# A change to a kernel

A Trainium2 kernel in raw Bass. Each change is traced through the code before it is run; then its result is given, and at the end why.

## The inputs

From the reference program:

~~~python
kernel_name = 'mk_gnn_resnorm_d4_gnn_r8_17ee26'
~~~

The reference program's inputs, by name, type and shape:

~~~text
x: float32 [6250, 64]
src: int32 [200000]
dst: int32 [200000]
edge_attr_32: float32 [200000, 32]
edge_attr_4: float32 [200000, 4]
edge_type_33: int32 [200000]
edge_type_64: int32 [200000]
L0_gnn_w1: float32 [32, 32]
L0_gnn_b1: float32 [32]
L0_gnn_w2: float32 [32, 1024]
L0_gnn_b2: float32 [1024]
L1_gnn_weight: float32 [8, 64, 64]
L1_gnn_w_comp: float32 [64, 8]
L1_gnn_loop_weight: float32 [64, 64]
L1_gnn_bias: float32 [64]
L2_gnn_weight: float32 [64, 64]
L2_gnn_bias: float32 [64]
L3_gnn_relation_emb: float32 [32, 64]
~~~

## The kernel

This version passes the check below. Parts that the changes do not touch are left out, as marked.

~~~python
from contextlib import ExitStack
import concourse.bass as bass
from concourse import mybir
ALU = mybir.AluOpType
ACT = mybir.ActivationFunctionType
F32 = mybir.dt.float32
I32 = mybir.dt.int32
U32 = mybir.dt.uint32
BF16 = mybir.dt.bfloat16
AX = mybir.AxisListType.X
P = 128
N, D, E = 6250, 64, 200000
NC = (N + P - 1) // P
NPAD = NC * P
LAST = N - (NC - 1) * P
EP = P
ET = 1600
EPAD = EP * ET - E
PAD_NODE = (NC + 1) * P
GS = 2 * P
BG = 8
BT = 2 * BG
NG = -(-(E + NC * (GS - 1)) // GS)
NB = -(-NG // BG)
NB += NB % 2
NG = NB * BG
NT = NG * 2
SLOTS = NG * GS
DUMP = dict(base=SLOTS + 1 - E, channel_multiplier=ET, allow_small_or_imprecise_dtypes=True)
MUL, HID, SH, NBAS, NREL1 = 16, 32, 4, 8, 64
NREL3 = 32
HP = 3 * HID
RA = HP + 16
R_SH, R_SRC, R_LANE, R_COEF = HP, HP + 4, HP + 5, HP + 8
RB = 4
TW = 104
T_REL, T_SQ, T_ALPHA, T_P2, T_S, T_NORM, T_USED = 64, 96, 97, 98, 99, 100, 101
# ... lines 38 to 43 stand in the diff
CBITS = (NC - 1).bit_length()
PACK = 24 // CBITS
SEED = 2
class Chain:
    def __init__(self, eng, sem):
        self.eng, self.sem, self.n = eng, sem, 0
    def step(self, ins):
        self.n += 1
        ins.then_inc(self.sem, 1)
    def sync(self):
        self.eng.wait_ge(self.sem, self.n)
    def do(self, ins):
        self.step(ins)
        self.sync()
    def restart(self):
        self.eng.sem_clear(self.sem)
        self.n = 0
def hold(eng, turn, sem, val):
    eng.wait_ge(sem, val)
    eng.sem_inc(turn, 1)
def alloc(nc, ctx):
    def sb(name, shape, dt=F32):
        return ctx.enter_context(nc.sbuf_tensor(name, shape, dt))
    def ps(name, shape, dt=F32):
        return ctx.enter_context(nc.psum_tensor(name, shape, dt))
    def sem(name):
        return ctx.enter_context(nc.semaphore(name))
    return sb, ps, sem
def rank_phase(nc, g, x, src, dst, rec_a, rec_b):
    with ExitStack() as ctx:
        sb, ps, sem = alloc(nc, ctx)
        raw = [sb(f"raw{k}", [EP, ET], I32) for k in range(2)]
        high_i = sb("high_i", [EP, ET], I32)
        high = sb("high", [EP, ET])
        mask = sb("mask", [EP, ET])
        run = sb("run", [EP, ET])
        ones = g["ones_et"]
        acc = sb("acc", [EP, ET])
        count = sb("count", [EP, NC])
        offs = sb("offs", [EP, NC])
        gi = sb("gi", [NC, 2], I32)
        gcol = sb("gcol", [NC, 2])
        g256 = sb("g256", [NC, P])
        gidx = g["gidx"]
        maps = sb("maps", [1, NG])
        cmp = sb("cmp", [NC, NG])
        fill = sb("fill", [P, 13 * RA])
# ... lines 91 to 119 left out
        def _(sp):
# ... lines 121 to 131 left out
            with sp.Fori(0, m_a) as m:
                sp.dma_start(ra[:, bass.ds(m, 1), :], fill[:, :]).then_inc(filled, 16)
            with sp.Fori(0, m_b) as m:
                sp.dma_start(rb[:, bass.ds(m, 1), :], fill_b[:, :]).then_inc(filled, 16)
# ... lines 136 to 150 left out
        def _(dve):
# ... lines 152 to 170 left out
            for k in range(1):
                with dve.Fori(0, NC) as c:
                    ch.do(dve.tensor_scalar(mask[:, :], high[:, :], g["row"][0:EP, bass.ds(c, 1)], 0.0, ALU.is_equal, ALU.add,
                                            accum_out=count[:, bass.ds(c, 1)]))
# ... lines 175 to 200 left out
                with dve.Fori(0, NC) as c:
                    ch.do(dve.tensor_scalar(mask[:, :], high[:, :], g["row"][0:EP, bass.ds(c, 1)], None, ALU.is_equal))
                    ch.do(dve.tensor_tensor_scan(run[:, :], ones[:, :], mask[:, :], offs[:, bass.ds(c, 1)], ALU.mult, ALU.add))
# ... lines 204 to 208 left out
        sb, _, sem = alloc(nc, ctx)
# ... lines 210 to 232 left out
def scatter_phase(nc, g, ea_t, ea4, type64, w1, b1, w_comp, rec_a):
    with ExitStack() as ctx:
        sb, ps, sem = alloc(nc, ctx)
        C = 16
        NBLK = ET // C
        W = C * EP
# ... lines 239 to 244 left out
        kinds = [sb(f"kinds{q}", [K_ALL, W]) for q in range(2)]
        t64 = [sb(f"t64_{q}", [NREL1, W], I32) for q in range(2)]
# ... lines 247 to 271 left out
        ready, chain_s, typed, hots, edges_done, deg_done, acted, split, turn = again
# ... lines 273 to 275 left out
        def _(sp):
# ... lines 277 to 280 left out
            with sp.Fori(0, NBLK // 2) as it:
                for q in range(2):
                    b = it * 2 + q
                    sp.wait_ge(edges_done, b + 1)
                    sp.dma_start(kinds[q][NREL1:K_ONE, :], ea_t[:, bass.ds(b * W, W)]).then_inc(in_loaded[q], 16)
                    sp.dma_start(t64[q][:, :], type64[:, bass.ds(b * W, W)].broadcast_to([NREL1, W])).then_inc(in_loaded[q], 16)
                    sp.wait_ge(sent[q], it * (16 * C) + 16)
                    sp.dma_start(rec[q][:, :, R_SH:R_SH + SH], ea4[:, bass.ds(b * C, C), :]).then_inc(sh_loaded[q], 16)
        @block.gpsimd
        def _(pool):
# ... lines 291 to 293 left out
            with pool.Fori(0, NBLK // 2) as it:
                for q in range(2):
# ... lines 296 to 299 left out
                    for j in range(C):
                        pool.indirect_dma_start(rec_a[:, :], bass.IndirectOffsetOnAxis(ap=slot[q][:, j:j + 1], axis=0),
# ... lines 302 to 362 left out
        def _(dve):
# ... lines 364 to 377 left out
            def count_node(c):
                ch.do(dve.tensor_scalar(mask[:, :], high[:, :], g["row"][0:EP, bass.ds(c, 1)], 0.0, ALU.is_equal, ALU.add,
                                        accum_out=count[:, bass.ds(c, 1)]))
            def order_node(c):
                ch.do(dve.tensor_scalar(mask[:, :], high[:, :], g["row"][0:EP, bass.ds(c, 1)], None, ALU.is_equal))
                ch.do(dve.tensor_tensor_scan(run[:, :], g["ones_et"][:, :], mask[:, :], offs[:, bass.ds(c, 1)], ALU.mult, ALU.add))
# ... lines 384 to 412 left out
            def blocks(it, first, beside):
                for q in range(2):
                    b = it * 2 + q
                    cols = bass.ds(b * C, C)
# ... lines 417 to 472 left out
        sb, ps, sem = alloc(nc, ctx)
# ... lines 474 to 514 left out
        sb, ps, sem = alloc(nc, ctx)
# ... lines 516 to 523 left out
        turn_done, copied, out_done, kept, turn = both
# ... lines 525 to 571 left out
def chunks(eng, gmap, word):
    v = eng.value_load(gmap[0:1, bass.ds(word, 1)], min_val=0, max_val=2 ** (CBITS * PACK) - 1)
    regs = [eng.to_reg((v >> (CBITS * f)) & (2 ** CBITS - 1)) for f in range(PACK)]
    return [eng.bass.s_assert_within(eng.snap(r), 0, NC - 1,
                                     skip_runtime_bounds_check_because="the map's entries are made with a minimum with NC - 1")
            for r in regs]
def add_groups(dve, ch, chunk, acc, part):
    for k, c in enumerate(chunk):
        at = acc[:, bass.ds(c, 1), :]
        ch.do(dve.tensor_tensor(at, at, part(k), ALU.add))
def product_phase(nc, g, x, w2, b2, rec_a, stage_b, rec_b, acc):
    with ExitStack() as ctx:
        sb, ps, sem = alloc(nc, ctx)
# ... lines 585 to 593 left out
        idx = [sb(f"l0_idx{q}", [P, BT], U32) for q in range(2)]
# ... lines 595 to 607 left out
        gathered = [sem(f"l0_gathered{q}") for q in range(2)]
        rcb_in, rcb_sent = [sem(f"rcb_in{q}") for q in range(2)], [sem(f"rcb_sent{q}") for q in range(2)]
        turned, kept, rad_done, tile_done, msg_done, sum_done, rec_used, w_done, turn, chain_s, pc, feat_done, w_split, w_stacked, added = (
            sem("l0_" + n) for n in ("turned", "kept", "rad_done", "tile_done", "msg_done", "sum_done",
                                     "rec_used", "w_done", "turn", "chain", "pool_chain", "feat_done", "w_split", "w_stacked", "added"))
# ... lines 613 to 616 left out
        def _(sp):
# ... lines 618 to 624 left out
            def load(it, q):
# ... lines 626 to 628 left out
                sp.dma_start(rec[q][:, :, :].rearrange("p (n k) r -> p n (k r)", k=2),
                             ra[:, bass.ds(b * BG, BG), :]).then_inc(rec_in[q], 16)
# ... lines 631 to 634 left out
            with sp.Fori(0, SB // 2 - 1) as it:
                for q in range(2):
                    load(it + 1, q)
                    sp.wait_ge(rcb_sent[q], it * (16 * BT) + 16 * BT)
                    sp.dma_start(rcb[q][:, :, :], stage_b[:, bass.ds((it * 2 + (q + 2)) * BT, BT), :]).then_inc(rcb_in[q], 16)
# ... lines 640 to 643 left out
        def _(pool):
            ch = Chain(pool, pc)
            def one(it, q, scattering):
                b = it * 2 + q
                hold(pool, turn, rec_in[q], it * 16 + 16)
                ch.step(pool.tensor_copy(idx[q][:, :], rec[q][:, :, R_SRC]))
                ch.step(pool.tensor_copy(g["src_a"][:, bass.ds(b * BT, BT)], rec[q][:, :, R_SRC]))
                ch.step(pool.tensor_copy(g["lane_a"][:, bass.ds(b * BT, BT)], rec[q][:, :, R_LANE]))
                ch.sync()
                for j in range(BT):
                    pool.indirect_dma_start(xg[q][:, j, :], None, x[:, :],
                                            bass.IndirectOffsetOnAxis(ap=idx[q][:, j:j + 1], axis=0)).then_inc(gathered[q], 16)
                hold(pool, turn, gathered[q], it * (16 * BT) + 16 * BT)
# ... lines 657 to 671 left out
                if scattering:
                    hold(pool, turn, rcb_in[q], it * 16 + 16)
                    for j in range(BT):
                        pool.indirect_dma_start(rec_b[:, :], bass.IndirectOffsetOnAxis(ap=rcb[q][:, j, 3:4].bitcast(U32), axis=0),
# ... lines 676 to 706 left out
        def _(pe):
# ... lines 708 to 712 left out
            Q = BT // 4
# ... lines 714 to 755 left out
        def _(dve):
# ... lines 757 to 804 left out
            def body(b, q, it, left):
# ... lines 806 to 810 left out
                    dve.sem_inc(tile_done, 1)
                    if j >= BT - BG // PACK:
                        chunk.extend(chunks(dve, g["map"][0], b * (BG // PACK) + (j - (BT - BG // PACK))))
                reduce(BT - 1, q, 0)
                ch.sync()
                sh1 = rec[q][:, :, R_SH + 1:R_SH + SH]
                m1 = msg[:, :, :].rearrange("p t (w i) -> p t w i", i=3)
                ch.step(dve.tensor_tensor(m1, bc(red[q][:, :, MUL:2 * MUL].unsqueeze(3), [P, BT, MUL, 3]),
                                          bc(sh1.unsqueeze(2), [P, BT, MUL, 3]), ALU.mult))
                ch.do(dve.tensor_tensor(red[q][:, :, 2 * MUL:3 * MUL], red[q][:, :, 2 * MUL:3 * MUL], red[q][:, :, 0:MUL], ALU.add))
                dve.sem_inc(rec_used, 1)
                dve.sem_inc(msg_done, 1)
                def add(k):
                    if k == 0:
                        dve.wait_ge(sum_done, b + 1 + SEED)
                    at = acc[:, bass.ds(chunk[k], 1), :]
                    ch.step(dve.tensor_tensor(at, at, p_sum[:, k:k + 1, :], ALU.add))
                if left:
                    first_tiles(b + 1, 1 - q, add)
                else:
                    for k in range(BG):
                        add(k)
                        ch.sync()
                ch.sync()
                dve.sem_inc(added, 1)
                ch.restart()
            first_tiles(0, 0)
            ch.sync()
            ch.restart()
            all_blocks(dve, NB, body)
            ch.do(dve.tensor_scalar(g["inv_out"][:, :], g["deg"][1][:, :], 1.0, None, ALU.max))
            ch.do(dve.reciprocal(g["inv_out"][:, :], g["inv_out"][:, :]))
def quad_blocks(eng, blocks, body):
    with eng.Fori(0, blocks // 4 - 1) as it:
        for u in range(4):
            body(it * 4 + u, u, it, 2)
    for u in range(4):
        body(blocks - 4 + u, u, blocks // 4 - 1, 1 if u < 3 else 0)
def relation_phase(nc, g, table, rec_a, z):
    with ExitStack() as ctx:
        sb, ps, sem = alloc(nc, ctx)
        idx = [sb(f"l1_idx{u}", [P, BT], U32) for u in range(4)]
        coef = [sb(f"coef{u}", [P, BT, NBAS]) for u in range(4)]
        hot = [sb(f"l1_hot{q}", [P, BT, P]) for q in range(2)]
        xg = [sb(f"l1_xg{u}", [P, BT, D]) for u in range(4)]
        outer = [sb(f"outer{k}", [P, 2, NBAS, D]) for k in range(3)]
        p_sum = [ps(f"l1_sum{k}", [P, NBAS * D]) for k in range(4)]
# ... lines 858 to 864 stand in the diff
        ctx.callback(clear_shared, nc, both)
        block = ctx.enter_context(nc.Block())
        ra = rec_a[0:SLOTS, :].rearrange("(n p k) r -> p n k r", p=P, k=2)
        @block.sync
        def _(sp):
            sp.sem_inc(coef_ready, 4)
            with sp.Fori(0, NB // 4) as it:
                for u in range(4):
                    b = it * 4 + u
                    sp.wait_ge(coef_ready, b + 1)
                    for k in range(2):
                        sp.dma_start(coef[u][:, :, :].rearrange("p (n k) r -> p n k r", k=2)[:, :, k, :],
                                     ra[:, bass.ds(b * BG, BG), k, R_COEF:RA]).then_inc(coef_in[u], 16)
        @block.scalar
        def _(act):
            act.activation(p_row[:, 0:P], g["row"][:, :], ACT.Copy).then_inc(row_ready, 1)
            with act.Fori(0, NB // 4) as it:
                for u in range(4):
                    b = it * 4 + u
                    hold(act, turn, coef_in[u], it * 32 + 32)
                    hold(act, turn, coef_used, b + 1)
                    act.activation(p_coef[u % 2][:, 0:BT * NBAS].rearrange("p (t n) -> p t n", n=NBAS), coef[u][:, :, :], ACT.Copy).then_inc(coef_ready, 1)
        @block.gpsimd
        def _(pool):
            with pool.Fori(0, NB // 4) as it:
# ... lines 890 to 899 stand in the diff
            with pe.Fori(0, NB // 2) as it:
                for q in range(2):
                    b = it * 2 + q
                    hold(pe, turn, hot_done, b + 1)
                    for k in range(BG):
                        hold(pe, turn, outer_done, b * BG + (k + 1))
                        hold(pe, turn, added, b * BG + (k + 1))
                        for j in range(2):
                            ins = pe.matmul(p_sum[k % 4][:, :], hot[q][:, 2 * k + j, :],
                                            outer[k % 3][:, j, :, :].rearrange("p b d -> p (b d)"), start=(j == 0), stop=(j == 1))
                        ins.then_inc(sum_done, 1)
        @block.vector
        def _(dve):
            ch = Chain(dve, chain_s)
            for u in range(4):
                dve.tensor_copy(idx[u][:, :], g["src_a"][:, u * BT:(u + 1) * BT]).then_inc(idx_ready, 1)
            ch.do(dve.memset(z[:, :, :], 0.0))
            ch.restart()
            dve.sem_inc(coef_used, SEED)
            dve.sem_inc(added, 4)
            dve.wait_ge(row_ready, 1)
            lane3 = bc(p_row[:, 0:P].unsqueeze(1), [P, BT, P])
            def hots(q, b):
                ch.do(dve.tensor_tensor(hot[q][:, :, :], lane3, bc(g["lane_a"][:, bass.ds(b * BT, BT)].unsqueeze(2), [P, BT, P]),
                                        ALU.is_equal))
                dve.sem_inc(hot_done, 1)
            def body(b, u, it, left):
                chunk = []
                def add(k):
# ... lines 929 to 935 stand in the diff
                    two = slice(2 * k, 2 * k + 2)
                    ch.step(dve.tensor_tensor(outer[k % 3][:, :, :, :], bc(pc[:, two, :].unsqueeze(3), [P, 2, NBAS, D]),
                                              bc(xg[u][:, two, :].unsqueeze(2), [P, 2, NBAS, D]), ALU.mult))
                    if k % PACK == 0:
                        chunk.extend(chunks(dve, g["map"][0], b * (BG // PACK) + k // PACK))
                    if k >= 2:
                        dve.wait_ge(chain_s, ch.n - 1)
                        add(k - 2)
                        dve.wait_ge(chain_s, ch.n - 1)
                    else:
                        ch.sync()
                    dve.sem_inc(outer_done, 1)
                    if k >= 3:
                        dve.sem_inc(added, 1)
                ch.sync()
                dve.sem_inc(coef_used, 1)
                if left == 2:
                    dve.tensor_copy(idx[u][:, :], g["src_a"][:, bass.ds((b + 4) * BT, BT)]).then_inc(idx_ready, 1)
                if left:
                    hots((u + 1) % 2, b + 1)
                for k in (BG - 2, BG - 1):
                    ch.sync()
                    add(k)
                ch.sync()
                dve.sem_inc(added, 3)
                ch.restart()
            hots(0, 0)
            ch.restart()
            quad_blocks(dve, NB, body)
def basis_phase(nc, g, x, loop_w, z, wt, acc):
    with ExitStack() as ctx:
        sb, ps, sem = alloc(nc, ctx)
        K = NBAS * D // P
        M = 7
        w = sb("basis_w", [P, K, D])
        w_loop = sb("loop_w", [D, D])
        turned = [sb(f"b_turned{q}", [P, K, P]) for q in range(2)]
        x_turned = [sb(f"b_x_turned{q}", [D, P]) for q in range(2)]
        p_turn = [ps(f"b_turn{q}", [P, K, P]) for q in range(2)]
        p_x = [ps(f"b_x_turn{q}", [D, 512]) for q in range(2)]
        p_out = [ps(f"b_out{q}", [P, 512]) for q in range(2)]
        loaded = sem("b_loaded")
        both = shared(g, ("turn_done", "copied", "out_done", "kept", "t_turn", "t_x_copied"))
        turn_done, copied, out_done, kept, turn, x_copied = both
        ctx.callback(clear_shared, nc, both)
        block = ctx.enter_context(nc.Block())
        @block.sync
# ... lines 983 to 996 left out
                    dve.tensor_copy(acc[:, m * M:(m + 1) * M, :], p_out[m % 2][:, 0:M * D].rearrange("p (k d) -> p k d", d=D)).then_inc(kept, 1)
            m = NC // M - 1
            dve.wait_ge(out_done, NC)
            dve.tensor_copy(acc[:, m * M:(m + 1) * M, :], p_out[m % 2][:, 0:M * D].rearrange("p (k d) -> p k d", d=D)).then_inc(kept, 1)
        @block.tensor
        def _(pe):
            def turns(i):
                if i >= 2:
                    hold(pe, turn, copied, i - 1)
                    hold(pe, turn, x_copied, i - 1)
                for k in range(K):
                    pe.transpose(p_turn[i % 2][:, k, :], z[:, i, k * P:(k + 1) * P], g["ident"][:, :])
                pe.transpose(p_x[i % 2][:, 0:P], x[:, i, :], g["ident"][:, :]).then_inc(turn_done, 1)
            turns(0)
            pe.wait_ge(loaded, 32)
            for i in range(NC):
                if i + 1 < NC:
                    turns(i + 1)
                hold(pe, turn, copied, i + 1)
                hold(pe, turn, x_copied, i + 1)
                if i % M == 0 and i >= 2 * M:
                    hold(pe, turn, kept, i // M - 1)
                at = p_out[i // M % 2][:, i % M * D:(i % M + 1) * D]
                for k in range(K):
                    pe.matmul(at, turned[i % 2][:, k, :], w[:, k, :], start=(k == 0), stop=False)
                pe.matmul(at, x_turned[i % 2][:, :], w_loop[:, :], start=False, stop=True).then_inc(out_done, 1)
        @block.scalar
        def _(act):
            for i in range(NC):
                hold(act, turn, turn_done, i + 1)
                if i >= 2:
                    hold(act, turn, out_done, i - 1)
                act.activation(turned[i % 2][:, :, :], p_turn[i % 2][:, :, :], ACT.Copy).then_inc(copied, 1)
def bias_phase(nc, g, bias, row, tag):
    with ExitStack() as ctx:
        _, _, sem = alloc(nc, ctx)
        done = sem("bias_in" + tag)
        block = ctx.enter_context(nc.Block())
        @block.sync
        def _(sp):
            sp.dma_start(row[:, :], bias.broadcast_to([P, D])).then_inc(done, 16)
            sp.wait_ge(done, 16)
def spread_phase(nc, g, table, acc):
    with ExitStack() as ctx:
        sb, ps, sem = alloc(nc, ctx)
        idx = [sb(f"l2_idx{u}", [P, BT], U32) for u in range(4)]
        hot = [sb(f"l2_hot{q}", [P, BT, P]) for q in range(2)]
# ... lines 1044 to 1050 stand in the diff
        block = ctx.enter_context(nc.Block())
        @block.scalar
        def _(act):
            act.activation(p_row[:, 0:P], g["row"][:, :], ACT.Copy).then_inc(row_ready, 1)
            for u in range(4):
                act.activation(idx[u][:, :], g["src_a"][:, u * BT:(u + 1) * BT], ACT.Copy).then_inc(idx_ready, 1)
            with act.Fori(0, NB // 4 - 1) as it:
                for u in range(4):
                    b = it * 4 + u
                    hold(act, turn, sum_done, b + 1)
                    act.activation(idx[u][:, :], g["src_a"][:, bass.ds((b + 4) * BT, BT)], ACT.Copy).then_inc(idx_ready, 1)
        @block.gpsimd
        def _(pool):
            with pool.Fori(0, NB // 4) as it:
# ... lines 1065 to 1081 stand in the diff
                                        stop=(j % 2 == 1))
                    ins.then_inc(sum_done, 1)
        @block.vector
        def _(dve):
            ch = Chain(dve, chain_s)
            ch.do(dve.memset(acc[:, :, :], 0.0))
            ch.restart()
            dve.sem_inc(added, SEED)
            dve.wait_ge(row_ready, 1)
            lane3 = bc(p_row[:, 0:P].unsqueeze(1), [P, BT, P])
            def hots(q, b):
                ch.do(dve.tensor_tensor(hot[q][:, :, :], lane3,
                                        bc(g["lane_a"][:, bass.ds(b * BT, BT)].unsqueeze(2), [P, BT, P]), ALU.is_equal))
                dve.sem_inc(hot_done, 1)
            def body(b, u, it, left):
                if left:
                    hots((u + 1) % 2, b + 1)
                chunk = [c for w in range(BG // PACK) for c in chunks(dve, g["map"][0], b * (BG // PACK) + w)]
                dve.wait_ge(sum_done, b + 1)
                add_groups(dve, ch, chunk, acc, lambda k: p_sum[u % 2][:, k:k + 1, :])
                ch.restart()
                dve.sem_inc(added, 1)
            hots(0, 0)
            ch.restart()
            quad_blocks(dve, NB, body)
def scale_phase(nc, g, h, table):
    with ExitStack() as ctx:
        _, _, sem = alloc(nc, ctx)
        stored = sem("sc_stored")
        both = shared(g, ("n_chain", "var_done", "root_done", "x_done"))
        chain_s, rooted, degreed, h_done = both
        ctx.callback(clear_shared, nc, both)
        block = ctx.enter_context(nc.Block())
        @block.vector
        def _(dve):
            ch = Chain(dve, chain_s)
            ch.do(dve.tensor_scalar(g["stat"][:, :], g["deg"][1][:, :], 1.0, None, ALU.add))
            dve.sem_inc(degreed, 1)
            dve.wait_ge(rooted, 1)
            ch.do(dve.reciprocal(g["dis"][:, :], g["stat"][:, :]))
            ch.do(dve.tensor_tensor(h[:, :, :], h[:, :, :], bc(g["dis"][:, :].unsqueeze(2), [P, NC, D]), ALU.mult))
            dve.sem_inc(h_done, 1)
        @block.scalar
        def _(act):
            act.wait_ge(degreed, 1)
            act.activation(g["stat"][:, :], g["stat"][:, :], ACT.Sqrt).then_inc(rooted, 1)
        @block.sync
# ... lines 1129 to 1134 left out
        _, _, sem = alloc(nc, ctx)
# ... lines 1136 to 1144 left out
        _, _, sem = alloc(nc, ctx)
# ... lines 1146 to 1153 left out
        sb, ps, sem = alloc(nc, ctx)
# ... lines 1155 to 1194 left out
        sb, ps, sem = alloc(nc, ctx)
# ... lines 1196 to 1246 left out
        sb, ps, sem = alloc(nc, ctx)
# ... lines 1248 to 1270 left out
            ch.sync()
            ch.do(dve.tensor_tensor(wrap[:, 0:1], wrap[:, 0:1], wrap[:, 1:2], ALU.add))
            ch.do(dve.tensor_tensor(lane_rel[:, :], wrap[:, 0:1], g["lane"][0:m, 0:1], ALU.add))
            ch.do(dve.tensor_copy(rel_parts[0:NREL3, :], rel_tab[:, :]))
            ch.do(dve.tensor_tensor(rest[:, :], rel_tab[:, :], rel_parts[0:NREL3, :], ALU.subtract))
            ch.do(dve.tensor_copy(part[0][:, :], rest[:, :]))
            ch.do(dve.tensor_tensor(part[1][:, :], rest[:, :], part[0][:, :], ALU.subtract))
            dve.sem_inc(split, 1)
            for k in range(2):
                dve.wait_ge(turned, k + 1)
                ch.do(dve.tensor_copy(stage[k][:, :, :], p_rows[k][:, :, :]))
                dve.sem_inc(staged, 1)
        @block.sync
        def _(sp):
            w = NT // list_i.shape[1]
            sp.dma_start(list_i, g["dst_b"][:, :].rearrange("p (b w) -> p b w", w=w)).then_inc(stored, 16)
            for k, name in enumerate(("lane_b", "rel_b")):
                sp.dma_start(list_e[:, :, k, :], g[name][:, :].rearrange("p (b w) -> p b w", w=w)).then_inc(stored, 16)
            sp.wait_ge(split, 1)
            for k in range(2):
                sp.dma_start(rel_parts[(k + 1) * NREL3:(k + 2) * NREL3, :], part[k][:, :]).then_inc(stored, 16)
            for k, rows in enumerate((rows_l, rows_r)):
                sp.wait_ge(staged, k + 1)
                sp.dma_start(rows.rearrange("o (c p e) -> (o p) c e", p=P, e=P), stage[k][:, :, :]).then_inc(stored, 16)
            sp.wait_ge(stored, 112)
def hop_phase(nc, g, parts, rel_parts, lane_rel, rows_l, rows_r, list_i, list_e, table, acc, tag):
    with ExitStack() as ctx:
        sb, ps, sem = alloc(nc, ctx)
        W, Q, H, N2 = HU * BT, HU * BT // 4, BT // 4, HU * BT // 2
        NW = NT // W
        SPAN = BT * P
        HP8 = BT // 2
        idx = [sb(f"h_idx{q}" + tag, [P, W], U32) for q in range(2)]
        ends = [sb(f"h_ends{q}" + tag, [P, 2, W], BF16) for q in range(2)]
        hot = [sb(f"h_hot{k}" + tag, [P, HP8, P]) for k in range(3)]
        rhot = sb("h_rhot" + tag, [P, W, NREL3], BF16)
        tg = [sb(f"tail{q}" + tag, [P, W, TW]) for q in range(2)]
        hg = sb("head" + tag, [P, W, T_PICK])
        rg = sb("rel" + tag, [P, W, D + 2])
        tr = sb("t_dot_r" + tag, [P, W])
        hot_t = [sb(f"hot_t{k}" + tag, [P, BT, P], BF16) for k in range(3)]
        rhot_t = [sb(f"rhot_t{k}" + tag, [3 * NREL3, BT, P], BF16) for k in range(3)]
        v2 = hot[2][:, :, :].rearrange("p t (a d) -> p (t a) d", d=D)
        sc = sb("sc" + tag, [P, 38, W])
        lanes = sb("h_lanes" + tag, [P, 3 * HP8])
        one = sb("h_one" + tag, [P, 1])
        p_head = [ps(f"h_head{k}" + tag, [P, 4, P]) for k in range(3)]
# ... lines 1318 to 1324 stand in the diff
        (hot_done, edge_hot, picked, taken, rel_taken, sum_done, tails_used, tails_read, ends_used, turn, row_ready, chain_s, asked, told,
         relu_done, added, scaled, away) = both[:18]
        rows_in, idx_in, ends_in = both[18:21], both[21:23], both[23:25]
        ctx.callback(clear_shared, nc, both)
        block = ctx.enter_context(nc.Block())
        @block.sync
        def _(sp):
            def lists(b, q):
                sp.dma_start(idx[q][:, :], list_i[:, bass.ds(b, 1), :].rearrange("p o w -> p (o w)")).then_inc(idx_in[q], 16)
            def edge_ends(b, q):
                sp.dma_start(ends[q][:, :, :].rearrange("p k w -> p (k w)"),
                             list_e[:, bass.ds(b, 1), :, :].rearrange("p o k w -> p (o k w)")).then_inc(ends_in[q], 16)
            def rows(b, u):
                h = u % 3
                hold(sp, turn, picked, b * Q + AHEAD + (0, H * 2 - Q, H * 3 - Q, H)[u])
                at = bass.ds((b * HU + u) * SPAN, SPAN)
                sp.dma_start(hot_t[h][:, :, :].rearrange("p t e -> p (t e)"),
                             rows_l[:, at].broadcast_to([P, SPAN])).then_inc(rows_in[h], 16)
                sp.dma_start(rhot_t[h][:, :, :].rearrange("p t e -> p (t e)"),
                             rows_r[:, at].broadcast_to([3 * NREL3, SPAN])).then_inc(rows_in[h], 16)
            def body(b, q, it, left):
                if left == 2:
                    hold(sp, turn, tails_read, b + 2)
                    lists(b + 2, q)
                if left:
                    rows(b + 1, 3)
                if left == 2:
                    rows(b + 2, 1)
                    hold(sp, turn, ends_used, b + 2)
                    edge_ends(b + 2, q)
                    rows(b + 2, 2)
                    rows(b + 2, 0)
            for b in range(2):
                lists(b, b)
                edge_ends(b, b)
                for u in (1, 2, 0):
                    rows(b, u)
                if b == 0:
                    rows(0, 3)
            all_blocks(sp, NW, body)
        @block.gpsimd
        def _(pool):
            with pool.Fori(0, NW // 2) as it:
                for q in range(2):
# ... lines 1369 to 1381 stand in the diff
                return chunks(pe, g["map"][1], b * (N2 // PACK) + u)
            def pick(b, k, chunk):
                u, i = k // H, k % H
                if k == 0 or k == 3 * H:
                    hold(pe, turn, hot_done, b * HU + (3 if k == 0 else 4))
                hold(pe, turn, taken, b * Q + (max(0, k - 2) + 1))
                for j in range(4):
                    for part in range(3):
                        pe.matmul(p_head[k % 3][:, j, 0:T_PICK], hot_t[u % 3][:, 4 * i + j, :],
                                  parts[:, bass.ds(chunk[k // 2][2 * (k % 2) + j // 2], 1), part, :], start=(part == 0), stop=(part == 2))
                hold(pe, turn, rel_taken, b * Q + (k + 1))
                for j in range(4):
                    ins = pe.matmul(p_rel[k % 2][:, j, 0:D + 2], rhot_t[u % 3][:, 4 * i + j, :], rel_parts[:, :], start=True, stop=True)
                ins.then_inc(picked, 1)
            def body(b, q, it, left):
                chunk = {w: words(b + 1, w) for w in range(2 * HU)} if left else {}
                for u in range(HU):
                    hold(pe, turn, added, b * HU + (u + 1))
                    hold(pe, turn, relu_done, b * HU + (u + 1))
                    for j in range(u * BT, u * BT + BT):
                        if j % HP8 == 0:
                            hold(pe, turn, edge_hot, b * (2 * HU) + (j // HP8 + 1))
                        ins = pe.matmul(p_sum[u % 2][:, j % BT // 2, :], hot[j // HP8 % 3][:, j % HP8, :], hg[:, j, 0:D],
                                        start=(j % 2 == 0), stop=(j % 2 == 1))
                        if j % HP8 == HP8 - 1:
                            ins.then_inc(sum_done, 1)
                    if left:
                        for k in range(2 * u, 2 * u + 2 if u < HU - 1 else Q):
                            pick(b + 1, k, chunk)
            pe.sem_inc(picked, AHEAD)
            first = {w: words(0, w) for w in range(2 * HU)}
            for k in range(Q):
                pick(0, k, first)
            all_blocks(pe, NW, body)
        NORM, T, INV, A1, A2, HV, VV = 0, 2, 4, 6, 8, 10, 14
        ROOTS_IN, ROOTS, SUB_IN, SUB, LOG_IN, LOG = 34, 36, 30, 31, 32, 33
        @block.scalar
        def _(act):
            def quads(b, which):
                for k in which:
                    hold(act, turn, picked, b * Q + (k + 1 + AHEAD))
                    act.activation(rg[:, 4 * k:4 * k + 4, :], p_rel[k % 2][:, :, 0:D + 2], ACT.Copy).then_inc(rel_taken, 1)
                    act.activation(hg[:, 4 * k:4 * k + 4, :], p_head[k % 3][:, :, 0:T_PICK], ACT.Copy).then_inc(taken, 1)
            def relations(u):
                for j in range(u * BT, u * BT + BT):
                    ins = act.activation(rg[:, j, 0:D], rg[:, j, 0:D], ACT.Copy, scale=sc[:, 19, j:j + 1])
                ins.then_inc(scaled, 1)
# ... lines 1429 to 1434 left out
            def body(b, q, it, left):
                hold(act, turn, asked, b * (5 + HU) + 1)
# ... lines 1437 to 1439 left out
                hold(act, turn, asked, b * (5 + HU) + 2)
                act.activation(sc[:, ROOTS:ROOTS + 2, :], sc[:, ROOTS_IN:ROOTS_IN + 2, :], ACT.Sqrt).then_inc(told, 1)
                hots(b, 2)
                hold(act, turn, asked, b * (5 + HU) + 3)
                act.activation(sc[:, SUB, :], sc[:, SUB_IN, :], ACT.Sqrt).then_inc(told, 1)
                hold(act, turn, asked, b * (5 + HU) + 4)
                act.activation(sc[:, LOG, :], sc[:, LOG_IN, :], ACT.Ln).then_inc(told, 1)
                hold(act, turn, asked, b * (5 + HU) + 5)
                relations(0)
                relations(1)
                for u in range(HU):
                    z = slice(u * BT, u * BT + BT)
                    hold(act, turn, asked, b * (5 + HU) + (6 + u))
# ... lines 1453 to 1455 left out
                    elif left:
# ... lines 1457 to 1459 left out
                if left:
                    quads(b + 1, range(2 * HU - 2, Q))
# ... lines 1462 to 1464 left out
            quads(0, range(Q))
            all_blocks(act, NW, body)
        @block.vector
        def _(dve):
            ch = Chain(dve, chain_s)
            ch.step(dve.memset(acc[:, :, :], 0.0))
            ch.step(dve.memset(one[:, :], 1.0))
            ch.sync()
            ch.restart()
            dve.sem_inc(tails_used, 2 * HU)
            dve.sem_inc(tails_read, 1)
            dve.sem_inc(ends_used, 1)
            dve.sem_inc(added, 2)
            dve.wait_ge(row_ready, 1)
            lane3 = bc(p_row[:, 0:P].unsqueeze(1), [P, HP8, P])
            rel3 = bc(p_row[:, 0:NREL3].unsqueeze(1), [P, W, NREL3])
            tt, ts, stt = dve.tensor_tensor, dve.tensor_scalar, dve.scalar_tensor_tensor
            MUL_, ADD, SUB_ = ALU.mult, ALU.add, ALU.subtract
            def unit(u):
                return slice(u * BT, u * BT + BT)
            def compares(b, u):
                h = u % 3
                dve.wait_ge(rows_in[h], (b * 2 + (u // 3 + 1)) * 32 if h == 0 else (b + 1) * 32)
                ch.step(ts(hot_t[h][:, :, :], hot_t[h][:, :, :], g["lane"][:, 0:1], None, ALU.is_equal))
                ch.step(ts(rhot_t[h][:, :, :], rhot_t[h][:, :, :], lane_rel[:, 0:1], None, ALU.is_equal))
                ch.sync()
                dve.sem_inc(hot_done, 1)
            def hots(q, b, m):
                z = slice(m * HP8, m * HP8 + HP8)
                dve.wait_ge(sum_done, b * (2 * HU) + (m - 2))
                apart(tt, hot[m % 3][:, :, :], lane3, bc(ends[q][:, 0, z].unsqueeze(2), [P, HP8, P]), ALU.is_equal)
            def relation_hots(q, it):
                dve.wait_ge(ends_in[q], it * 16 + 16)
                ch.do(tt(rhot[:, :, :], rel3, bc(ends[q][:, 1, :].unsqueeze(2), [P, W, NREL3]), ALU.is_equal))
            def apart(f, *a, **k):
                if ch.n > 1:
                    dve.wait_ge(chain_s, ch.n - 1)
                ch.step(f(*a, **k))
            def between(add, u):
                if add is None:
                    ch.sync()
                else:
                    add(u)
            def with_relation(vec, out, u, add, k):
                apart(tt, v2[:, :, 0:NREL3], vec[:, unit(u), T_REL:T_REL + NREL3], rhot[:, unit(u), :], MUL_)
                between(add, k)
                apart(dve.tensor_reduce, out[:, unit(u)], v2[:, :, 0:NREL3], AX, ADD)
# ... lines 1512 to 1518 stand in the diff
            def heads(q, b, add=None):
                t = tg[q]
                for u in range(HU):
                    z = unit(u)
                    mine = add if u in (1, 2) else None
                    k = 4 * (u - 1)
                    dve.wait_ge(taken, b * Q + ((u + 1) * H + 1))
                    if u == 1 and add is not None:
                        add(None)
                    with_relation(hg, sc[:, HV + 1, :], u, mine, k)
                    apart(tt, v2[:, :, :], hg[:, z, 0:D], t[:, z, 0:D], MUL_)
                    between(mine, k + 2)
                    apart(dve.tensor_reduce, sc[:, HV, z], v2[:, :, :], AX, ADD)
                    between(mine, k + 3)
                dve.wait_ge(rel_taken, b * Q + (Q + 2))
                ch.step(dve.tensor_copy(sc[:, NORM, :], t[:, :, T_NORM]))
                ch.step(dve.tensor_copy(sc[:, NORM + 1, :], rg[:, :, D + 1]))
                ch.step(dve.tensor_copy(sc[:, VV, :], t[:, :, T_SQ]))
                ch.step(dve.tensor_copy(sc[:, VV + 1, :], rg[:, :, D]))
                ch.step(dve.tensor_copy(lanes[:, :], ends[q][:, 0, 0:3 * HP8]))
                ch.sync()
            def body(b, q, it, left):
                h, t, r = hg, tg[q], rg
                def op(f):
                    for half in range(2):
                        z = slice(half * (W // 2), (half + 1) * (W // 2))
                        def S(i):
                            return sc[:, i, z]
                        def S2(i):
                            return sc[:, i:i + 2, z]
                        def E(c):
                            return h[:, z, c]
                        def B2(a):
                            return bc(a.unsqueeze(1), [P, 2, W // 2])
                        if ch.n > 1:
                            dve.wait_ge(chain_s, ch.n - 1)
                        ch.step(f(S, S2, E, B2, z))
                op(lambda S, S2, E, B2, z: dve.reciprocal(S2(INV), S2(NORM)))
                op(lambda S, S2, E, B2, z: ts(S(13), E(T_S), TINY, None, ALU.max))
                op(lambda S, S2, E, B2, z: dve.reciprocal(S(13), S(13)))
                op(lambda S, S2, E, B2, z: tt(S2(NORM), S2(NORM), B2(S(13)), MUL_))
                ch.sync()
                dve.sem_inc(asked, 1)
                if left:
                    compares(b + 1, 1)
                    compares(b + 1, 2)
                dve.wait_ge(told, b * 4 + 1)
# ... lines 1566 to 1674 left out
                def adder(u):
                    def add(k):
                        if k is None:
                            dve.wait_ge(sum_done, b * (2 * HU) + (2 * u + 2))
                            return
                        at = acc[:, bass.ds(chunk[u * BG + k], 1), :]
# ... lines 1681 to 1688 left out
                for u in range(HU):
# ... lines 1690 to 1705 left out
                    dve.wait_ge(scaled, b * HU + (u + 1))
# ... lines 1707 to 1741 left out
        sb, ps, sem = alloc(nc, ctx)
# ... lines 1743 to 1778 left out
        _, _, sem = alloc(nc, ctx)
# ... lines 1780 to 1787 left out
        _, _, sem = alloc(nc, ctx)
# ... lines 1789 to 1795 left out
def run(nc, x, src, dst, ea_t, ea4, type33, type64, w1, b1, w2, b2, wt, w_comp, loop_w, bias1, w_l2, bias2, rel_emb, out):
# ... lines 1797 to 1801 left out
    list_i = nc.dram_tensor("list_i", (P, NT // (HU * BT), HU * BT), U32, kind="Internal").ap()
    list_e = nc.dram_tensor("list_e", (P, NT // (HU * BT), 2, HU * BT), BF16, kind="Internal").ap()
# ... lines 1804 to 1807 left out
        sb, _, _ = alloc(nc, top)
# ... lines 1809 to 1922 left out
~~~

## The check

Each version is built for the chip and then run in the instruction-level simulator with its race detector on. The run must end, and the outputs must be finite and agree with the reference within bounds. A version can fail by a data race, a semaphore race, a deadlock, NaN or inf, wrong values, a read of memory that it has not written, or a refusal by the build. The simulator fills memory that was never written with NaN and refuses most reads of bytes that still belong to an earlier tile. The race detector takes semaphore waits and drains, with what follows from them, as order. Queue order serves between TensorE's matmuls and transposes, except in the row-tile case below; on another engine it does not order a compute instruction's write after an earlier compute instruction's read, whatever the distance. It also counts as data races, when nothing orders them, two engines on one PSUM bank and 32-partition quadrant, reads included; two matmuls from different row tiles of one tiling mode into one bank and quadrant; and two Pool instructions in which different Q7 cores both read or both write the same 16 partitions, the cores being counted from each operand's start partition. A wait on an engine's compute instruction covers its earlier compute instructions. Most reads of SBUF or PSUM bytes last written under another tensor's name are refused, padding included.

## Change 1, to the kernel above

~~~diff
--- before.py
+++ after.py
@@ -38,6 +38,7 @@
 T_PICK = T_S + 1
 HU = 4
 AHEAD = 16
+FOUR = 4
 LN_EPS = 1e-5
 TINY = 1e-15
 TANH_ONE = 7.99881172180175781
@@ -858,7 +859,7 @@
         p_coef = [ps(f"l1_pcoef{q}", [P, 512]) for q in range(2)]
         p_row = ps("l1_row", [P, 512])
         coef_in = [sem(f"coef_in{u}") for u in range(4)]
-        gathered = [sem(f"l1_gathered{u}") for u in range(4)]
+        gathered = [[sem(f"l1_gathered{u}_{k}") for k in range(2)] for u in range(2)]
         both = shared(g, ["h_" + n for n in ("row_ready", "coef_ready", "coef_used", "idx_ready", "hot_done", "outer_done", "sum_done",
                                              "turn", "chain", "added")])
         row_ready, coef_ready, coef_used, idx_ready, hot_done, outer_done, sum_done, turn, chain_s, added = both
@@ -890,10 +891,13 @@
                 for u in range(4):
                     hold(pool, turn, idx_ready, it * 4 + (u + 1))
                     for j in range(BT):
-                        if u and j == BT // 2:
-                            hold(pool, turn, gathered[u - 1], it * (16 * BT) + 16 * BT)
+                        k = j // FOUR
+                        if j % FOUR == 0 and k >= 2:
+                            hold(pool, turn, gathered[u % 2][k % 2], (it * 2 + u // 2) * (8 * BT) + (k // 2) * (16 * FOUR))
+                        elif j % FOUR == 0 and u:
+                            hold(pool, turn, gathered[(u - 1) % 2][k], (it * 2 + (u - 1) // 2) * (8 * BT) + 8 * BT)
                         pool.indirect_dma_start(xg[u][:, j, :], None, table[:, :],
-                                                bass.IndirectOffsetOnAxis(ap=idx[u][:, j:j + 1], axis=0)).then_inc(gathered[u], 16)
+                                                bass.IndirectOffsetOnAxis(ap=idx[u][:, j:j + 1], axis=0)).then_inc(gathered[u % 2][k % 2], 16)
         @block.tensor
         def _(pe):
             pe.sem_inc(sum_done, SEED)
@@ -929,7 +933,8 @@
                     dve.wait_ge(sum_done, b * BG + (k + 1 + SEED))
                     at = z[:, bass.ds(chunk[k], 1), :]
                     ch.step(dve.tensor_tensor(at, at, p_sum[k % 4][:, :].unsqueeze(1), ALU.add))
-                dve.wait_ge(gathered[u], it * (16 * BT) + 16 * BT)
+                for k in range(2):
+                    dve.wait_ge(gathered[u % 2][k], (it * 2 + u // 2) * (8 * BT) + 8 * BT)
                 dve.wait_ge(coef_ready, b + 5)
                 pc = p_coef[u % 2][:, 0:BT * NBAS].rearrange("p (t n) -> p t n", n=NBAS)
                 for k in range(BG):
@@ -1044,7 +1049,7 @@
         xg = [sb(f"l2_xg{u}", [P, BT, D]) for u in range(4)]
         p_sum = [ps(f"l2_sum{q}", [P, BG, D]) for q in range(2)]
         p_row = ps("l2_row", [P, 512])
-        gathered = [sem(f"l2_gathered{u}") for u in range(4)]
+        gathered = [[sem(f"l2_gathered{u}_{k}") for k in range(2)] for u in range(2)]
         both = shared(g, ["h_" + n for n in ("row_ready", "idx_ready", "hot_done", "sum_done", "added", "turn", "chain")])
         row_ready, idx_ready, hot_done, sum_done, added, turn, chain_s = both
         ctx.callback(clear_shared, nc, both)
@@ -1065,17 +1070,21 @@
                 for u in range(4):
                     hold(pool, turn, idx_ready, it * 4 + (u + 1))
                     for j in range(BT):
-                        if u and j == BT // 2:
-                            hold(pool, turn, gathered[u - 1], it * (16 * BT) + 16 * BT)
+                        k = j // FOUR
+                        if j % FOUR == 0 and k >= 2:
+                            hold(pool, turn, gathered[u % 2][k % 2], (it * 2 + u // 2) * (8 * BT) + (k // 2) * (16 * FOUR))
+                        elif j % FOUR == 0 and u:
+                            hold(pool, turn, gathered[(u - 1) % 2][k], (it * 2 + (u - 1) // 2) * (8 * BT) + 8 * BT)
                         pool.indirect_dma_start(xg[u][:, j, :], None, table[:, :],
-                                                bass.IndirectOffsetOnAxis(ap=idx[u][:, j:j + 1], axis=0)).then_inc(gathered[u], 16)
+                                                bass.IndirectOffsetOnAxis(ap=idx[u][:, j:j + 1], axis=0)).then_inc(gathered[u % 2][k % 2], 16)
         @block.tensor
         def _(pe):
             with pe.Fori(0, NB // 4) as it:
                 for u in range(4):
                     b = it * 4 + u
                     hold(pe, turn, hot_done, b + 1)
-                    hold(pe, turn, gathered[u], it * (16 * BT) + 16 * BT)
+                    for k in range(2):
+                        hold(pe, turn, gathered[u % 2][k], (it * 2 + u // 2) * (8 * BT) + 8 * BT)
                     hold(pe, turn, added, b + 1)
                     for j in range(BT):
                         ins = pe.matmul(p_sum[u % 2][:, j // 2, :], hot[u % 2][:, j, :], xg[u][:, j, :], start=(j % 2 == 0),
@@ -1318,7 +1327,7 @@
         p_rel = [ps(f"h_rel{k}" + tag, [P, 4, P]) for k in range(2)]
         p_sum = [ps(f"h_sum{k}" + tag, [P, BG, D]) for k in range(2)]
         p_row = ps("h_row" + tag, [P, 512])
-        gathered = [[sem(f"h_gathered{q}_{u}" + tag) for u in range(HU)] for q in range(2)]
+        gathered = [[sem(f"h_gathered{u}_{k}" + tag) for k in range(2)] for u in range(HU)]
         both = shared(g, ["h_" + n for n in ("hot_done", "edge_hot", "picked", "taken", "rel_taken", "sum_done", "tails_used", "tails_read", "ends_used",
                                              "turn", "row_ready", "chain", "asked", "told", "relu_done", "added", "scaled", "away",
                                              "rows_in0", "rows_in1", "rows_in2", "idx_in0", "idx_in1", "ends_in0", "ends_in1")])
@@ -1369,13 +1378,15 @@
                     b = it * 2 + q
                     hold(pool, turn, idx_in[q], it * 16 + 16)
                     for j in range(W):
-                        u = j // BT
+                        u, k = j // BT, j % BT // FOUR
                         if j % BT == 0:
                             hold(pool, turn, tails_used, b * HU + (u + 1))
-                        if u and j % BT == BT // 2:
-                            hold(pool, turn, gathered[q][u - 1], it * (16 * BT) + 16 * BT)
+                        if j % FOUR == 0 and k >= 2:
+                            hold(pool, turn, gathered[u][k % 2], b * (8 * BT) + (k // 2) * (16 * FOUR))
+                        elif j % FOUR == 0 and u:
+                            hold(pool, turn, gathered[u - 1][k], b * (8 * BT) + 8 * BT)
                         pool.indirect_dma_start(tg[q][:, j, :], None, table[:, :],
-                                                bass.IndirectOffsetOnAxis(ap=idx[q][:, j:j + 1], axis=0)).then_inc(gathered[q][u], 16)
+                                                bass.IndirectOffsetOnAxis(ap=idx[q][:, j:j + 1], axis=0)).then_inc(gathered[u][k % 2], 16)
         @block.tensor
         def _(pe):
             def words(b, u):
@@ -1512,7 +1523,8 @@
                 between(add, k + 1)
             def tails(q, it, add=None):
                 for u in range(HU):
-                    dve.wait_ge(gathered[q][u], it * (16 * BT) + 16 * BT)
+                    for k in range(2):
+                        dve.wait_ge(gathered[u][k], (it * 2 + q) * (8 * BT) + 8 * BT)
                     with_relation(tg[q], tr, u, add, 2 * u)
                 ch.sync()
                 dve.sem_inc(tails_read, 1)
~~~

### Trace

1. The hunks in order.
- `FOUR = 4` is a new constant, used as the group size of the gathers.
- relation_phase: `gathered` goes from 4 semaphores, one per u, to `gathered[u % 2][k % 2]`, still 4.
- relation_phase Pool: hold points move to j = 0, 4, 8, 12, and the increment goes to `gathered[u % 2][k % 2]`. `xg[u]` and `idx[u]` keep their indices.
- relation_phase DVE: one wait of 256 per trip becomes two waits of 128 per block of a parity.
- spread_phase: the same three edits, with PE as the waiting engine.
- hop_phase: `gathered[q][u]` becomes `gathered[u][k]`, 8 semaphores either way, with no split by q. Pool holds and the DVE waits in `tails` change to match.

2. Sizes. BG = 8, BT = 16, NC = 49. E + 49·255 = 212495, so the ceiling over 256 is 831, NB = 104, NT = 1664. W = 64, NW = 26. One block has 16 gathers in groups k = 0..3 of four, and each gather adds 16. Groups 0 and 2 go to column 0 and groups 1 and 3 to column 1, so each semaphore gains 128 = 8·BT per block. The final value in relation_phase is 52·128 = 6656, against 26·256 = 6656 before. In hop_phase it is 26·128 = 3328 either way. The semaphore count and range do not grow.

3. Can Pool hang on its own holds? At it = 0, u = 0, k = 2, the wait is `gathered[0][0] >= 64`, and group 0 has been issued. At k = 3 it is `gathered[0][1] >= 64`, and group 1 has been issued. At u = 1, k = 0 it is `gathered[0][0] >= 128`, fed by groups 0 and 2 of u = 0. At u = 3, k = 2, it is (0 + 1)·128 + 64 = 192 on `gathered[1][0]`: 128 from u = 1 plus 64 from its own group 0. Every target counts only gathers already issued, so there is no hang here.

4. Are the consumer targets right? DVE at it = 0, u = 2 waits for 1·128 + 128 = 256 on both of `gathered[0]`: u = 0 plus u = 2. At it = 25, u = 3: 51·128 + 128 = 6656, the final value. In `tails`, (it·2 + q) is b, and b = 25 gives 3328. The totals match.

5. Does sharing one semaphore between u and u + 2 keep the increments apart? A consumer wait for block b identifies its data only if block b + 2 cannot increment the semaphore before block b has landed. Three of the four hand-overs in relation_phase:
- u = 0 to u = 2: Pool at u = 1 has `elif j % FOUR == 0 and u:` and waits for both halves of u = 0. Closed.
- u = 1 to u = 3: the holds at u = 2 wait for u = 1. Closed.
- u = 2 to u = 0 of the next trip: the holds at u = 3 wait for u = 2. Closed.

6. The fourth is u = 3 to u = 1 of the next trip, at the edge it = 0 to it = 1. Block 3 issues groups 2 and 3 on `gathered[1][0]` and `gathered[1][1]`; both reach 256 when done. Pool's last holds in block 3 only ask for 192 on each, which covers groups 0 and 1. Then it = 1, u = 0: at k = 0 and k = 1 the condition `and u` is false, so there is no hold on `gathered[1]`. At k = 2 and k = 3 the holds are on `gathered[0]` for 2·128 + 64 = 320. At u = 1 the hold at k = 0 is on `gathered[0][0]` for 384. Then four gathers of block 5 add 64 to `gathered[1][0]`. Pool has never waited for that semaphore to reach 256.

7. Does another wait stop Pool there? Block 5 passes `hold(pool, turn, idx_ready, it * 4 + (u + 1))`, value 6. DVE gives 4 at the start, the fifth at the end of body 0 and the sixth at the end of body 1. So only body 1 is known to have ended, while DVE's wait for block 3 comes in body 3. The old semaphore was first reused four blocks later: block 7 needs idx_ready 8, which comes after body 3, hence after DVE's wait on block 3. With distance two, that protection no longer reaches.

8. Does the landing of block 4 prove that block 3 has landed? Pool waits on gathers issued later, on the same queue. The Trainium skill's page "DMA: Bandwidth & Descriptors" says that two DMAs through the same engine are not ordered on completion in general, and warns that where in-flight DMAs share a semaphore, a wait can pass before the earlier one has fully landed, because the later one's early engine completions fill the count. It does describe the semaphore write as strongly ordered within one SDMA engine, and SWDGE as posting from all 16 engines for any shape. If every gather put a share of data and its increment on each engine in order, a full 16 on a later gather would suggest that earlier ones had landed. The checker, however, orders by waits, and its "covers its earlier ones" rule is stated for an engine's instructions, not for asynchronous gathers. The hold on `gathered[0]` is therefore not a clear closure.

9. The numbers of the hole: DVE in body 3 waits for `gathered[1][0] >= 256`. Groups 0 and 2 of block 1 and group 0 of block 3 give 192. The last 64 may come from group 2 of block 3 or from group 0 of block 5. Different increments can meet the same wait, which is a semaphore race. The same holds for `gathered[1][1]` with group 1 of block 5, whose hold is again only on `gathered[0][1]`. The consequence, `xg[3]` being read while its gather is still writing, would be a data race that follows from it.

10. spread_phase repeats the pattern. PE in block 3 waits for 256 on `gathered[1][k]`. ACT's refills of idx depend on `sum_done` of b + 1, so block 5's idx needs only block 1's sums. The u = 0 exemption is the same.

11. hop_phase: `gathered[3]` of b = 0 is next used at b = 1, u = 3. Within b = 0 the second half of u = 3 is never held on. At b = 1 the u = 0 groups wait on `gathered[0]` only, and u = 1..3 wait on `gathered[0..2]` before the first gather of u = 3. `tails_used` for b = 1, u = 3 needs 8, and DVE seeds `2 * HU` = 8, so Pool may reach it before DVE has read anything. The wait `gathered[3][0] >= 128` for b = 0 can then be met by 64 from b = 1's group 0. This is the same hole; formerly the split by q, with `tails_used`, kept those uses apart.

12. Name and memory checks. `for k in range(2)` in the DVE body ends before `for k in range(BG)`, and `add(k)` takes its own parameter, so no closure is disturbed. `tails` passes `2 * u` and not k. The new holds are ordinary waits, and no new operand or buffer appears, so nothing suggests a refusal or unwritten bytes.

13. Weighing. Values, totals and liveness close. What remains open is the missing hold for block u = 3 at the trip edge, met first in relation_phase between blocks 3 and 5 and again in the two later phases. It rests on waits and not on a lucky schedule, so a checker of semaphore order should report it even if the numbers come out right. The doubt is whether the later gathers' completion counts as covering the earlier ones. The forecast is a semaphore race.

Verdict before the run: it fails with a semaphore race (chance of passing: 24 in 100).

### Result

The version passed the check. It also gave the right result on a Trainium2 chip.

## Why change 1 passed

A near version failed with a semaphore race:

~~~text
SemaphoreRace: DVE (I-4528) waits for semaphore $171 l1_gathered1 >= 128, which can be met by Pool (I-4138) (incremented it to 80), Pool (I-4141) (incremented it to 96), Pool (I-4144) (incremented it to 112), Pool (I-4147) (incremented it to 128) and also by Pool (I-4138) (incremented it to 80), Pool (I-4141) (incremented it to 96), Pool (I-4144) (incremented it to 112), Pool (I-4147) (incremented it to 128), Pool (I-4170) (incremented it to 144), Pool (I-4173) (incremented it to 160), Pool (I-4176) (incremented it to 176), Pool (I-4179) (incremented it to 192), Pool (I-4211) (incremented it to 256): on hardware the wait may pass after either.
~~~

From that version to this one (the hunks that bear on the fault; 6 others are left out):

~~~diff
--- before.py
+++ after.py
@@ -860,5 +860,5 @@
         p_row = ps("l1_row", [P, 512])
         coef_in = [sem(f"coef_in{u}") for u in range(4)]
-        gathered = [sem(f"l1_gathered{k}") for k in range(2)]
+        gathered = [[sem(f"l1_gathered{u}_{k}") for k in range(2)] for u in range(2)]
         both = shared(g, ["h_" + n for n in ("row_ready", "coef_ready", "coef_used", "idx_ready", "hot_done", "outer_done", "sum_done",
                                              "turn", "chain", "added")])
@@ -894,8 +894,9 @@
                         k = j // FOUR
                         if j % FOUR == 0 and k >= 2:
-                            hold(pool, turn, gathered[k % 2], (it * 4 + u) * (8 * BT) + (k // 2) * (16 * FOUR))
+                            hold(pool, turn, gathered[u % 2][k % 2], (it * 2 + u // 2) * (8 * BT) + (k // 2) * (16 * FOUR))
+                        elif j % FOUR == 0 and u:
+                            hold(pool, turn, gathered[(u - 1) % 2][k], (it * 2 + (u - 1) // 2) * (8 * BT) + 8 * BT)
                         pool.indirect_dma_start(xg[u][:, j, :], None, table[:, :],
-                                                bass.IndirectOffsetOnAxis(ap=idx[u][:, j:j + 1], axis=0)).then_inc(gathered[k % 2], 16)
-                    hold(pool, turn, gathered[0], (it * 4 + u) * (8 * BT) + 8 * BT)
+                                                bass.IndirectOffsetOnAxis(ap=idx[u][:, j:j + 1], axis=0)).then_inc(gathered[u % 2][k % 2], 16)
         @block.tensor
         def _(pe):
@@ -934,5 +935,5 @@
                     ch.step(dve.tensor_tensor(at, at, p_sum[k % 4][:, :].unsqueeze(1), ALU.add))
                 for k in range(2):
-                    dve.wait_ge(gathered[k], b * (8 * BT) + 8 * BT)
+                    dve.wait_ge(gathered[u % 2][k], (it * 2 + u // 2) * (8 * BT) + 8 * BT)
                 dve.wait_ge(coef_ready, b + 5)
                 pc = p_coef[u % 2][:, 0:BT * NBAS].rearrange("p (t n) -> p t n", n=NBAS)
~~~

The place most likely to break is the reuse of `gathered[1][k]` by block 5 while the last gathers of block 3 are open, because `and u` skips the previous-block hold at u = 0. Block 4's own holds close it. At k = 2, `hold(pool, turn, gathered[u % 2][k % 2], ...)` asks for 2·128 + 64 = 320 on `gathered[0][0]`. Only block 4's group 0 can complete that count, and it is issued after all of block 3. With that count full, block 3 has landed before block 5 starts.

The DMA page supports this for the chip. On SWDGE all 16 engines post the +1, and each post lands only after every earlier write from its engine.

The near version lacked such a wait. Pool (I-4138 to I-4147) raise `l1_gathered1` from 64 to 128, which is block 0's group 3, since that semaphore takes 64 from group 1 and 64 from group 3 of each block. The hold at the end of the block was on `gathered[0]` for 128, met by group 2, which is issued earlier. Block 1's group 1, I-4170 to I-4179, then raised the same semaphore to 192. Splitting by `u % 2` puts a whole block, with its own holds at k = 2 and k = 3, between a block and the next one on its semaphores, so a covering wait precedes every reuse; the `elif` hold also waits directly for the block before. In hop_phase, block 1's hold for 192 on `gathered[0][0]` covers block 0's u = 3.

The trace in hindsight. Step 8 went wrong: "The hold on `gathered[0]` is therefore not a clear closure." It assumed that the DMA page's warning on a shared semaphore applies. That warning concerns a wait which a later DMA's early completions can fill. The hold for 320 needs every increment issued on `gathered[0][0]` so far, and step 8 itself quoted the two facts, strong ordering per engine and 16 posting engines, that carry it back over block 3.

Step 9 is false in consequence: group 0 of block 5 cannot supply the last 64, since Pool has passed the hold for 320 before issuing it. Steps 10 and 11 fail likewise. Step 11 named the holds of block 1's u = 0 groups on `gathered[0]`, but missed that the one for 192 on `gathered[0][0]` precedes the next use of `gathered[3]` and covers its earlier one. Step 6 was literally right that Pool never waits for 256 on `gathered[1][0]`, but no such wait is needed. The passing version therefore has none of the three suspected holes, and the open hole and the forecast of step 13 fall with them.

To carry over. When gathers on one Pool queue share rotating semaphores, look before each reuse for a wait whose full count needs the last gather of the earlier use or one issued after it, on whichever semaphore it stands. A wait met by a gather issued before that use, as in the near version, does not cover it.
